# A change to a kernel

A Trainium2 kernel in raw Bass. Each change is traced through the code before it is run; then its result is given, and at the end why.

## The inputs

From the reference program:

~~~python
kernel_name = 'mk_perceiver_d2_seqx_r4_c86b9d'
~~~

The reference program's inputs, by name, type and shape:

~~~text
x: float32 [32, 64, 256]
ctx_768: float32 [32, 256, 192]
mask_BxS2_bk0: bool [32, 256]
L0_xattn_W_q: float32 [256, 512]
L0_xattn_W_k: float32 [192, 512]
L0_xattn_W_v: float32 [192, 512]
L0_xattn_W_o: float32 [512, 256]
L0_xattn_b_o: float32 [256]
L0_attn_wq: float32 [256, 256]
L0_attn_wk_a: float32 [64, 256]
L0_attn_wk_b: float32 [256, 64]
L0_attn_wv_a: float32 [64, 256]
L0_attn_wv_b: float32 [256, 64]
L0_attn_wo: float32 [256, 256]
L0_ffn_weight: float32 [256, 256]
L0_ffn_ln_gamma: float32 [256]
L0_ffn_ln_beta: float32 [256]
L1_xattn_Wq: float32 [256, 256]
L1_xattn_bq: float32 [256]
L1_xattn_Wk: float32 [256, 192]
L1_xattn_bk: float32 [256]
L1_xattn_Wv: float32 [256, 192]
L1_xattn_bv: float32 [256]
L1_xattn_Wo: float32 [256, 256]
L1_xattn_bo: float32 [256]
L1_attn_ln_scale: float32 [256]
L1_attn_ln_bias: float32 [256]
L1_attn_W_hidden: float32 [256, 1024]
L1_attn_b_hidden: float32 [1024]
L1_attn_W_qk: float32 [256, 128]
L1_attn_b_qk: float32 [128]
L1_attn_os_weight: float32 [2, 128]
L1_attn_os_bias: float32 [2, 128]
L1_attn_W_out: float32 [512, 256]
L1_attn_b_out: float32 [256]
L1_ffn_router_w: float32 [160, 256]
L1_ffn_expert_bias: float32 [160]
L1_ffn_w_gate: float32 [160, 128, 256]
L1_ffn_w_down: float32 [160, 256, 128]
L1_ffn_w_gate_shared: float32 [128, 256]
L1_ffn_w_down_shared: float32 [256, 128]
~~~

## The kernel

This version passes the check below. Parts that the changes do not touch are left out, as marked.

~~~python
from contextlib import ExitStack
from math import sqrt
import numpy as np
import concourse.bass as bass
from concourse import mybir
F32 = mybir.dt.float32
I32 = mybir.dt.int32
U32 = mybir.dt.uint32
U8 = mybir.dt.uint8
ALU = mybir.AluOpType
ACT = mybir.ActivationFunctionType
AX = mybir.AxisListType
P = 128
BATCHES, SEQ, DIM = 32, 64, 256
CTX, CDIM = 256, 192
TILES = BATCHES * SEQ // P
H0, D0 = 8, 64
H1, D1 = 16, 16
TOKENS = BATCHES * SEQ
EXPERTS, TOPK, INTER = 160, 8, 128
BLOCKS = -(-((TOKENS * TOPK + EXPERTS * (P - 1)) // P) // 4) * 4
ROWS = BLOCKS * P
PAIRS = TOKENS * TOPK
PAGES = (PAIRS + EXPERTS * (P - 1)) // P
EARLY = 8
PAGE_BITS = 16
WIDE = 272
NEG = -3.4028234663852886e38
class Chain:
    def __init__(self, nc, ctx, eng, name):
        self.eng, self.sem, self.n = eng, ctx.enter_context(nc.semaphore(name)), 0
    def link(self, ins):
        self.n += 1
        ins.then_inc(self.sem, 1)
        self.eng.wait_ge(self.sem, self.n)
    def reset(self):
        if self.n:
            self.eng.sem_clear(self.sem)
        self.n = 0
# ... lines 40 to 53 left out
def bc(ap, axis, n):
    shape = list(ap.shape)
    shape[axis] = n
    return ap.broadcast_to(shape)
def phase2_weights(a, sb):
    loads = []
    def const(dst, src):
        loads.append((dst, src))
    def weights(name, rows, cols, p=P):
        w = sb(name, [p, rows // p, cols])
        const(w[:, :, :], a[name].rearrange("(c p) n -> p c n", p=p))
        return w
    def spread(name, n):
        w = sb(name, [P, n])
        const(w[:, :], bc(a[name].rearrange("(a n) -> a n", a=1), 0, P))
        return w
    def column(name, n):
        w = sb(name, [P, n])
        const(w[:, :], a[name])
        return w
    wf = weights("wf", DIM, DIM)
    wqd, wod = weights("wqd", DIM, DIM), weights("wod", DIM, DIM)
    wka, wkb = weights("wka2", P, DIM), weights("wkb2", P, DIM)
# ... lines 77 to 97 left out
    def __init__(self, nc, sem, name, plan):
        self.name, self.plan = name, plan
        self.sem = {e: sem(f"{name}_{e}") for e in ("pe", "dve", "act", "pool")}
        self.per, self.at = plan.get(name, ({e: 0 for e in self.sem}, {}))
        self.n, self.seen = {}, {}
    def done(self, i, e, ins, event):
        n = self.n.setdefault(i, {k: 0 for k in self.sem})
        n[e] += 1
        assert self.at.get(event, (e, n[e])) == (e, n[e]) and not any(v[e] for k, v in self.n.items() if k > i), (self.name, event, i)
        self.seen[event] = (e, n[e])
        self.plan[self.name] = (n, self.seen)
        ins.then_inc(self.sem[e], 1)
    def wait(self, eng, events, i):
        if i >= 0:
            e, k = max(self.at.get(event, ("pe", 1)) for event in ([events] if isinstance(events, str) else events))
            eng.wait_ge(self.sem[e], i * self.per[e] + k)
def weave(parts):
    due = []
    for start, part in parts:
        due.append([start + next(part), len(due), start, part])
    while due:
        due.sort()
        first = due[0]
        at = next(first[3], None)
        if at is None:
            due.remove(first)
        else:
            first[0] = max(first[0], first[2] + at)
def later_keys(nc, a, G, D, bank, cT, kT, vv, weights, s_ctx):
    pe, act, sp = nc.tensor, nc.scalar, nc.sync
    wka, wkb, wva, wvb, bkd = weights
    def keys_values(i, banks_free=None):
        z = i % 2
        yield -6.24
        G.wait(sp, "v3", i - 2)
        sp.dma_start(cT[z][:, :, :], a["ctx2"][i]).then_inc(s_ctx[z], 16)
        yield 8.64
        pe.wait_ge(s_ctx[z], (i // 2 + 1) * 16)
        if i == 0:
            banks_free()
        for m in range(2):
            D.wait(pe, f"e{4 + m}", i - 1)
            pe.matmul(bank[m][:, :], wka[:, 0, m * P:(m + 1) * P], cT[z][:, 0, :], start=True, stop=False)
        yield 13.06
        for m in range(2):
            r = slice(64 * m, 64 * m + 64)
            G.done(i, "pe", pe.matmul(bank[m][:, :], wkb[r, 0, m * P:(m + 1) * P], cT[z][r, 1, :], start=False, stop=True), f"k{m}")
        for m in range(2):
            yield (1.78, 15.72)[m]
            G.wait(act, f"k{m}", i)
            D.wait(act, "s1", i - 2)
            G.done(i, "act", act.activation(kT[z][:, m, :], bank[m][:, :], ACT.Identity, bias=bkd[:, m:m + 1]), f"k{m}e")
        yield -239.21
        for m in range(2):
            D.wait(pe, f"e{6 + m}", i - 1)
        for t in range(2):
            yield (-151.75, 20.80)[t]
            cols = slice(t * DIM, (t + 1) * DIM)
            for m in range(2):
                q = 2 * m + t
                pe.matmul(bank[2 + m][:, cols], cT[z][:, 0, q * P:(q + 1) * P], wva[:, 0, :], start=True, stop=False)
            for m in range(2):
                q, r = 2 * m + t, slice(64 * m, 64 * m + 64)
                G.done(i, "pe", pe.matmul(bank[2 + m][:, cols], cT[z][r, 1, q * P:(q + 1) * P], wvb[r, 0, :], start=False, stop=True), f"v{q}")
        for m in range(2):
            yield (21.90, -289.55)[m]
            G.wait(act, f"v{2 * m + 1}", i)
            D.wait(act, "pv", i - 2)
            G.done(i, "act", act.copy(vv[z][:, 2 * m:2 * m + 2, :], bank[2 + m][:, :].rearrange("p (c n) -> p c n", c=2)), f"v{m}e")
    return keys_values
def phase2(nc, a, turns, keys_values, routes, rings, sem, bank, X, XN, ident, small, dchain, pool_waits, resident, kT, vv, qs, qb, bg2, sc):
# ... lines 169 to 172 left out
    with ph:
        def sb(name, shape, dt=F32):
            return ph.enter_context(nc.sbuf_tensor(name, shape, dt))
        def pair(name, shape, dt=F32):
            return [sb(f"{name}{z}", shape, dt) for z in range(2)]
# ... lines 178 to 213 left out
        before = pair("before", [P, EXPERTS])
# ... lines 215 to 237 left out
        pe.wait_ge(s_max, 2)
        pe.matmul(bank[7][:, 0:1], ones[0:1, 0, :], sc[0:1, 3:4], start=True, stop=True).then_inc(s_max, 1)
        dve.wait_ge(s_max, 3)
        link(dve.tensor_copy(sc[:, 2:3], bank[7][:, 0:1]))
# ... lines 242 to 250 left out
        C, D, E, F, R, G = turns
        V, W, Y = (Count(nc, sem, n) for n in ("common_turn", "common_up", "common_down"))
        def halves(b):
            return b[:, 0:2 * P].rearrange("p (c n) -> p c n", c=2)
        def mean_var(S, i, st, x, name, scale=1.0, shift=1e-5):
            link(dve.bn_stats(st[:, 0:6], x))
            link(dve.bn_aggr(st[:, 6:8], st[:, 0:6]))
            S.done(i, "dve", dve.tensor_scalar(st[:, 8:9], st[:, 7:8], scale, shift, ALU.mult, ALU.add), name)
        def power(st):
            return pool.tensor_tensor(st[:, 9:10], st[:, 8:9], small[:, 0:1], ALU.pow)
# ... lines 261 to 564 left out
        def grow(j):
            R.wait(pool, "spot", j)
            R.wait(pool, "ids", j - 1)
            pool.tensor_scalar(grown[:, 0, :], need[:, :], float(P), None, ALU.mult)
            step(pool.tensor_tensor(grown[:, 1, :], need[:, :], fresh[:, 1, :], ALU.mult))
            pool.tensor_tensor(room[:, :], room[:, :], grown[:, 0, :], ALU.add)
            pool.tensor_tensor(lift[:, :], lift[:, :], grown[:, 0, :], ALU.add)
            R.done(j, "pool", pool.tensor_tensor(origin[:, :], origin[:, :], grown[:, 1, :], ALU.add), "grown")
        def stage_f(j):
# ... lines 574 to 643 left out
            for k in range(TOPK):
                yield (47.60, -147.38, -265.62, -402.66, -929.45, -425.55, -194.73, -197.20)[k]
                R.wait(pool, "ids", j)
                pool.indirect_dma_start(out=xs_d, out_offset=bass.IndirectOffsetOnAxis(ap=slot_id[z][:, k:k + 1], axis=0),
                                        in_=xw[z][:, k, :], in_offset=None, bounds_check=last_row, oob_is_err=False).then_inc(s_rows[z], 16)
            if j == TILES - 1:
                grow(j)
        def first_weights():
            yield -20.90
            sp.wait_ge(s_rows[0], 16 * TOPK)
            with nc.allow_non_contiguous_dma(reason="one word of each page"):
                sp.dma_start(todo_row[0:1, 0:EARLY], page_words(xs_d)[0:1, 0:EARLY, :].rearrange("p q o -> p (q o)")).then_inc(s_todo, 16)
            sp.wait_ge(s_todo, 16)
            D.wait(sp, "pv", TILES - 1)
            for r in range(EARLY):
                load_weights(sp, a, todo_row, r, w[r], s_w[r])
        def common_in():
            for n in range(TILES // 2):
                yield 1.60 * n
                if n == 0:
                    D.wait(sp, [f"pT{u}" for u in range(8)], TILES - 1)
                V.wait(sp, "pe", n - 3)
                for z in range(2):
                    sp.wait_ge(s_xf[z], (n + 1) * 16)
                sp.dma_start(ex[:, 5 + n % 3, :].rearrange("p (g n) -> p g n", g=2), xf_d.rearrange("(q g p) n -> q p g n", g=2, p=P)[n]).then_inc(s_common[n % 3], 16)
# ... lines 669 to 682 left out
        def common_up():
            for n in range(TILES // 2):
                yield 2.20 * n
                V.wait(pe, "act", n)
                W.wait(pe, "act", n - 2)
                for c in range(2):
                    last = pe.matmul(bank[2 + n % 2][:, 0:DIM], wgs[:, c, :], ex[:, n % 2, c * DIM:(c + 1) * DIM], start=(c == 0), stop=(c == 1))
                W.done("pe", last)
                W.wait(act, "pe", n)
                Y.wait(act, "pe", n - 2)
                W.done("act", act.activation(ex[:, 4, n % 2 * DIM:n % 2 * DIM + DIM], bank[2 + n % 2][:, 0:DIM], ACT.Silu))
        def common_down():
            for n in range(TILES // 2):
                yield 2.20 * n
                if n == 0:
                    D.wait(pe, "norm", TILES - 1)
                    E.wait(pe, ("x4", "x5"), TILES - 1)
                W.wait(pe, "act", n)
                Y.wait(pe, "dve", n - 3)
                for z in range(2):
                    at = n % 2 * DIM + z * P
                    last = pe.matmul(bank[4 + n % 3][:, z * DIM:(z + 1) * DIM], ex[:, 4, at:at + P], wds[:, 0, :], start=True, stop=True)
                Y.done("pe", last)
        def common_out():
            for n in range(TILES // 2):
                yield 2.20 * n
                Y.wait(dve, "pe", n)
                Y.done("dve", dve.tensor_tensor(X[:, 2 * n:2 * n + 2, :], bank[4 + n % 3][:, :].rearrange("p (g n) -> p g n", g=2), X[:, 2 * n:2 * n + 2, :], ALU.add))
# ... lines 711 to 722 left out
    def __init__(self, nc, sem, name):
        self.sem = {e: sem(f"{name}_{e}") for e in ("pe", "dve", "act")}
    def done(self, e, ins):
        ins.then_inc(self.sem[e], 1)
    def wait(self, eng, e, b):
        if b >= 0:
            eng.wait_ge(self.sem[e], b + 1)
def page_words(xs_d):
    return xs_d.rearrange("(q p) w -> p q w", p=P)[:, :, DIM + 1:DIM + 2]
def load_weights(sp, a, todo_row, q, dst, s_w):
    e = sp.value_load(todo_row[0:1, q:q + 1].bitcast(U32))
    sp.dma_start(dst, a["wexp"][bass.ds(e, 1)].rearrange("a p n -> (a p) n"), bounds_check="skip_entire_dma").then_inc(s_w, 16)
def experts(nc, a, sem, bank, ident, todo_row, xs_d, y_d, X, tops, rates, spots, wts, spare, rings, dchain, out):
    pe, dve, act, pool, sp = nc.tensor, nc.vector, nc.scalar, nc.gpsimd, nc.sync
    DEEP = 8
    UP, DOWN, AHEAD, STRIDE, WEIGHED = 2, 4, 6, 87, 12
    DOUBLES = 16
    ex, pT, xw, slot_id, w, xgT, h, s_rows, s_todo, s_w = rings
    ph = ExitStack()
    with ph:
        xg = ph.enter_context(nc.sbuf_tensor("xg", [P, DOUBLES, 2, WIDE], F32))
        y = ph.enter_context(nc.sbuf_tensor("y", [P, DEEP, DIM], F32))
        zw = ph.enter_context(nc.sbuf_tensor("zw", [P, TILES, TOPK], F32))
        total = ph.enter_context(nc.sbuf_tensor("total", [P, 4, TILES], F32))
        junk = ph.enter_context(nc.sbuf_tensor("junk", [P, 2, EXPERTS], F32))
# ... lines 748 to 753 left out
        T, U, D = (Count(nc, sem, n) for n in ("turn", "up", "down"))
# ... lines 755 to 759 left out
        def load(b):
            z = b % DEEP
            D.wait(sp, "pe", b - DEEP)
            load_weights(sp, a, todo_row, 2 * steps[b // 2] + b % 2, w[z], s_w[z])
        def load_rows(d):
            gone = d - DOUBLES
            if gone >= 0:
                T.wait(act, "pe", 2 * gone + 1)
                b = 2 * gone + 1
                act.wait_ge(s_y[b % DEEP], (b // DEEP + 1) * 16)
            act.dma_start(xg[:, d % DOUBLES, :, :], doubles[steps[d]]).then_inc(s_g[d % DOUBLES], 16)
        def turn(b):
            z, bk = b % DEEP, bank[b % 4]
            d = b // 2
            pe.wait_ge(s_g[d % DOUBLES], (d // DOUBLES + 1) * 16)
            T.wait(pe, "dve", b - 4)
            for c in range(2):
                last = pe.transpose(bk[:, c * P:(c + 1) * P], xg[:, d % DOUBLES, b % 2, c * P:(c + 1) * P], ident[:, :])
            T.done("pe", last)
            T.wait(dve, "pe", b)
            U.wait(dve, "pe", b - DEEP)
            T.done("dve", dve.tensor_copy(xgT[z][:, :, :], bk[:, 0:2 * P].rearrange("p (c n) -> p c n", c=2)))
        def up(b):
            z, bk = b % DEEP, bank[4 + b % 2]
            pe.wait_ge(s_w[z], (b // DEEP + 1) * 16)
            T.wait(pe, "dve", b)
            U.wait(pe, "act", b - 2)
            for c in range(2):
                last = pe.matmul(bk[:, 0:P], w[z][:, c * P:(c + 1) * P], xgT[z][:, c, :], start=(c == 0), stop=(c == 1))
            U.done("pe", last)
            U.wait(act, "pe", b)
            D.wait(act, "pe", b - DEEP)
            U.done("act", act.activation(h[z][:, :], bk[:, 0:P], ACT.Silu))
        def down(b):
# ... lines 794 to 803 left out
            pool.indirect_dma_start(out=y_d, out_offset=bass.IndirectOffsetOnAxis(ap=who, axis=0), in_=y[:, z, :],
                                    in_offset=None, bounds_check=last_pair, oob_is_err=False).then_inc(s_y[z], 16)
        def weigh(b):
            t, k = divmod(b, WEIGHED)
# ... lines 808 to 824 left out
        def spread(n):
            if n == 0:
                act.wait_ge(s_wts, 1)
            t, k = diags[n // TOPK], n % TOPK
            act.activation(diag[n], ident[:, :], ACT.Copy, scale=wts[:, t, k:k + 1]).then_inc(s_diag, 1)
# ... lines 830 to 853 left out
        RING = len(g)
# ... lines 855 to 875 left out
        for t in diags:
# ... lines 877 to 881 left out
            for k in range(TOPK):
                last = pe.matmul(bk[:, 0:DIM], diag[n * TOPK + k], g[t % RING][:, k, :], start=False, stop=(k == TOPK - 1))
            last.then_inc(s_mix, 1)
        pairs = [t for t in range(TILES) if sums[t] == "d"]
        for i in range(0, len(pairs), 2):
            for k in range(TOPK):
                for z in range(2):
                    t = pairs[i + z]
                    if k == 0:
# ... lines 891 to 893 left out
                        prev = X[:, t, :]
                    else:
                        dve.wait_ge(s_sum[z], i // 2 * TOPK + k)
                        prev = y[:, 2 * ((i + z) % 4) + (k - 1) % 2, :]
# ... lines 898 to 900 left out
        for t in range(TILES):
            n = place[t]
            if sums[t] == "p":
                act.wait_ge(s_mix, n + 1)
                act.copy(X[:, t, :], bank[n % 4][:, 0:DIM]).then_inc(s_copy, 1)
                act.wait_ge(s_copy, n + 1)
                act.dma_start(outs[t], X[:, t, :]).then_inc(s_out, 16)
            else:
                act.wait_ge(s_sum[n % 2], (n // 2 + 1) * TOPK)
                act.dma_start(outs[t], y[:, 2 * (n % 4) + (TOPK - 1) % 2, :]).then_inc(s_o[n % 4], 16)
# ... lines 911 to 913 left out
def phase1_weights(a, sb):
    groups = {"k": [], "q": [], "m": [], "v": [], "o": []}
    def load(group, name, shape, dst, src):
        buf = sb(name, shape)
        groups[group].append((dst(buf), src))
        return buf
    whole = lambda w: w[:, :]
    wka = load("k", "wk0a", [P, 512], whole, a["wk0a"])
    wkb = load("k", "wk0b", [P, 512], whole, a["wk0b"])
    wq = load("q", "wq0", [P, 2, 512], lambda w: w[:, :, :], a["wq0"].rearrange("(c p) n -> p c n", p=P))
    bo = load("m", "bo0", [P, DIM], whole, bc(a["bo0"].rearrange("(a n) -> a n", a=1), 0, P))
# ... lines 925 to 932 left out
    groups["o"].append((wraw[:, 0:2, :], a["wqs"].rearrange("(c p) n -> p c n", p=P)))
    groups["o"].append((wraw[0:64, 2, :], a["wkb"]))
    wlb = load("o", "wlb", [P, DIM], lambda w: w[64:128, :], a["wvb"])
    wla = load("o", "wla", [P, 2, P], lambda w: w[:, :, 0:64], a["wka"].rearrange("(c p) n -> p c n", p=P))
    groups["o"].append((wla[:, :, 64:128], a["wva"].rearrange("(c p) n -> p c n", p=P)))
    wos = load("o", "wos", [P, 2, DIM], lambda w: w[:, :, :], a["wos"].rearrange("(c p) n -> p c n", p=P))
    gam = load("o", "gam", [P, DIM], whole, bc(a["gam"].rearrange("(a n) -> a n", a=1), 0, P))
    bet = load("o", "bet", [P, DIM], whole, bc(a["bet"].rearrange("(a n) -> a n", a=1), 0, P))
    rope = load("o", "rope", [P, 2 * P], whole, bc(a["c_rope"], 0, P))
    return (wka, wkb, wq, bo, mk, wva, wvb, wo, wraw, wlb, wla, wos, gam, bet, rope, pTB), groups
def phase1(nc, a, plan, keys_values, sem, bank, X, XN, ident, head, small, dchain, resident, loads, prepared, sc, amaxes, xs_d):
    pe, dve, act, pool, sp = nc.tensor, nc.vector, nc.scalar, nc.gpsimd, nc.sync
    ph = ExitStack()
    with ph:
        def sb(name, shape, dt=F32):
            return ph.enter_context(nc.sbuf_tensor(name, shape, dt))
        def pair(name, shape, dt=F32):
            return [sb(f"{name}{z}", shape, dt) for z in range(2)]
        (wka, wkb, wq, bo, mk, wva, wvb, wo, wraw, wlb, wla, wos, gam, bet, rope, pTB), groups = phase1_weights(a, sb)
        tern, wf, wod = resident[0], resident[1], resident[3]
        bqd, bvd, bod, bg, bqk, cones = (resident[k] for k in (8, 10, 11, 16, 18, 28))
# ... lines 954 to 956 left out
        idle = sb("idle", [1, 2])
        cT = pair("cT1", [P, 2, 512])
        kT, cN = pair("kTA", [P, 4, 512]), pair("cNA", [P, 4, CDIM])
        stA = sb("stA", [P, 16])
        xnA = sb("xnA", [P, DIM])
# ... lines 962 to 967 left out
        pT = sb("pTA", [P, 4, 2, 2, P])
        low, high = pair("mixlow", [P, 2, 256]), pair("mixhigh", [P, 4, 2, 64])
        oT = sb("oTA", [P, 4, P])
        x1 = pair("x1", [P, DIM])
# ... lines 972 to 983 left out
        oTB = sb("oTB", [P, 2, P])
        t3 = sb("t3", [P, 2, DIM])
        s_setup, s_id, s_clear, s_load = sem("s_setup"), sem("s_id"), sem("s_clear"), sem("s_load")
        s_first, s_others = sem("s_first_x"), sem("s_other_x")
# ... lines 988 to 994 left out
        def fetch(queue, group):
            for dst, src in groups[group]:
                queue.dma_start(dst, src).then_inc(s_group[group], 16)
        def fetched(eng, group):
            eng.wait_ge(s_group[group], 16 * len(groups[group]))
# ... lines 1000 to 1007 left out
        for p in range(2):
            pool.memset(high[p][:, :, :, :], 0.0).then_inc(s_setup, 1)
        pool.memset(zeros[:, 0:DIM], 0.0).then_inc(s_setup, 1)
        pool.memset(zeros[:, DIM:DIM + 1].bitcast(U32), PAIRS).then_inc(s_setup, 1)
        pool.memset(zeros[:, DIM + 1:WIDE].bitcast(U32), EXPERTS).then_inc(s_setup, 1)
        for e in (dve, act, pool):
            e.wait_ge(s_setup, 7)
        K, Q, A, B = (Turns(nc, sem, n, plan) for n in ("K", "Q", "A", "B"))
        def mean_var(S, i, st, x, name, scale=1.0, shift=1e-5):
            link(dve.bn_stats(st[:, 0:6], x))
            link(dve.bn_aggr(st[:, 6:8], st[:, 0:6]))
            S.done(i, "dve", dve.tensor_scalar(st[:, 8:9], st[:, 7:8], scale, shift, ALU.mult, ALU.add), name)
        def power(st):
            return pool.tensor_tensor(st[:, 9:10], st[:, 8:9], small[:, 0:1], ALU.pow)
        def keys(i):
            z = i % 2
            yield -287.91
            K.wait(sp, "k3", i - 2)
            sp.dma_start(cT[z][:, :, :], a["ctx2"][i]).then_inc(s_ctx[z], 16)
            A.wait(sp, ("low0", "low1"), i - 2)
            sp.dma_start(cN[z][:, :, :], a["ctxn"][i]).then_inc(s_nat[z], 16)
            if i == 0:
                fetch(sp, "v")
                fetch(sp, "o")
                sp.dma_start(X[:, 1:TILES, :], xs[:, 1:TILES, :]).then_inc(s_others, 16)
            if i == 1:
                for dst, src in loads:
                    sp.dma_start(dst, src).then_inc(s_load, 16)
            for p in range(2):
                yield (8.91, -208.03)[p]
                if p == 0:
                    if i == 0:
                        fetched(pe, "k")
                    pe.wait_ge(s_ctx[z], (i // 2 + 1) * 16)
                for m in (2 * p, 2 * p + 1):
                    A.wait(pe, f"{('low', 'high')[m % 2]}{p}e", i - 1)
                    pe.matmul(bank[m][:, :], wka[:, m * P:(m + 1) * P], cT[z][:, 0, :], start=True, stop=False)
            for p in range(2):
                yield (15.24, -17.35)[p]
                for m in (2 * p, 2 * p + 1):
                    r = slice(64 * (m % 2), 64 * (m % 2) + 64)
                    K.done(i, "pe", pe.matmul(bank[m][:, :], wkb[r, m * P:(m + 1) * P], cT[z][r, 1, :], start=False, stop=True), f"k{m}")
        def keys_out(i):
            z = i % 2
            for m in range(4):
                yield (17.12, -13.34, 20.53, -44.59)[m]
                K.wait(act, f"k{m}", i)
                A.wait(act, "s1", i - 2)
                K.done(i, "act", act.copy(kT[z][:, m, :], bank[m][:, :]), f"k{m}e")
        def queries(i):
            z = i % 2
            yield 9.89
            if i == 0:
                dve.wait_ge(s_first, 16)
                pool.wait_ge(s_first, 16)
            if i == 1:
                dve.wait_ge(s_others, 16)
                pool.wait_ge(s_others, 16)
            mean_var(Q, i, stA, X[:, i, :], "var")
            yield -641.07
            Q.wait(pool, "var", i)
            Q.done(i, "pool", power(stA), "rstd")
            yield -113.64
            Q.wait(dve, "rstd", i)
            Q.wait(dve, "xnT", i - 1)
            Q.done(i, "dve", dve.tensor_scalar(xnA[:, :], X[:, i, :], stA[:, 6:7], stA[:, 9:10], ALU.subtract, ALU.mult), "xn")
            yield -560.85
            if i == 0:
                fetched(pool, "m")
                fetched(dve, "m")
            A.wait(pool, "x1", i - 2)
            Q.done(i, "pool", pool.tensor_tensor(xb[z][:, :], X[:, i, :], bo[:, :], ALU.add), "xb")
            dve.tensor_scalar(mb[:, :], mk[:, i, :], 1.0, -NEG, ALU.subtract, ALU.mult)
            yield -52.07
            Q.wait(pe, "xn", i)
            A.wait(pe, "pT2e", i - 1)
            if i == 0:
                pe.wait_ge(s_id, 16)
            for c in range(2):
                last = pe.transpose(bank[4][:, c * P:(c + 1) * P], xnA[:, c * P:(c + 1) * P], ident[:, :])
            Q.done(i, "pe", last, "xnT")
            yield 13.62
            Q.wait(act, "xnT", i)
            Q.wait(act, "q", i - 1)
            Q.done(i, "act", act.copy(xT[:, :, :], bank[4][:, 0:2 * P].rearrange("p (c n) -> p c n", c=2)), "xT")
            yield -43.15
            if i == 0:
                fetched(pe, "q")
            Q.wait(pe, "xT", i)
            for m in range(4):
                for c in range(2):
                    last = pe.matmul(bank[4][:, m * P:(m + 1) * P], wq[:, c, m * P:(m + 1) * P], xT[:, c, :], start=(c == 0), stop=(c == 1))
            Q.done(i, "pe", last, "q")
            yield 3.78
            Q.wait(act, "q", i)
            A.wait(act, "s1", i - 1)
            Q.done(i, "act", act.copy(qT[:, :, :], bank[4][:, :].rearrange("p (m n) -> p m n", m=4)), "qT")
        def unit(i, j):
            yield (24.05, 25.92, 26.68, 31.27)[j]
# ... lines 1107 to 1126 left out
            yield (27.28, 30.19, 32.08, 33.98)[j]
            A.wait(pool, f"rec{j}", i)
            A.done(i, "pool", pool.tensor_tensor(sm[:, j, :, :], sm[:, j, :, :], bc(rec[:, 2 * j:2 * j + 2].rearrange("p (n o) -> p n o", o=1), 2, 256),
                                                 ALU.mult), f"nrm{j}")
            yield (27.58, 30.49, 32.38, 34.28)[j]
            A.wait(pe, f"nrm{j}", i)
            if j == 0:
                Q.wait(pe, "qT", i)
            elif j == 1:
                A.wait(pe, "x1", i - 1)
            else:
                A.wait(pe, f"pT{j - 2}e", i)
            for n in range(2):
                for c in range(2):
                    at = (2 * n + c) * P
                    last = pe.transpose(bank[4 + j % 2][:, at:at + P], sm[:, j, n, c * P:(c + 1) * P], ident[:, :])
            A.done(i, "pe", last, f"pT{j}")
            yield (-259.75, -51.49, -143.84, -189.52)[j]
            eng, en, copy = ((dve, "dve", dve.tensor_copy), (act, "act", act.copy))[j % 2]
            A.wait(eng, f"pT{j}", i)
            A.wait(eng, ("low0", "low1")[j // 2], i - 1)
            A.done(i, en, copy(pT[:, j, :, :, :].rearrange("p n c q -> p (n c q)"), bank[4 + j % 2][:, :]), f"pT{j}e")
        def attend(i):
            z = i % 2
            for p in range(2):
                yield (18.38, 20.41)[p]
                Q.wait(pe, "qT", i)
                for m in (2 * p, 2 * p + 1):
                    K.wait(pe, f"k{m}e", i)
                for n in range(2):
                    m = 2 * p + n
                    for b in range(2):
                        for g in range(2):
                            rows = slice(64 * g, 64 * g + 64)
                            last = pe.matmul(bank[2 * p + g][64 * b:64 * b + 64, 256 * n:256 * n + 256], qT[rows, m, 64 * b:64 * b + 64],
                                             kT[z][rows, m, 256 * b:256 * b + 256], start=True, stop=True)
                A.done(i, "pe", last, f"s{p}")
        def blend(i, p):
            z = i % 2
            yield (38.10, 41.03)[p]
            for j in (2 * p, 2 * p + 1):
                A.wait(pe, f"pT{j}e", i)
            pe.wait_ge(s_nat[z], (i // 2 + 1) * 16)
            rows = pT[:, 2 * p:2 * p + 2, :, :, :].rearrange("p j n c q -> p (j n) c q")
            for b in range(2):
                for c in range(2):
                    pe.matmul(bank[2 * p][:, 256 * b:256 * b + 256].rearrange("p (h q) -> p h q", h=4), cN[z][:, 2 * b + c, 0:P],
                              rows[:, :, c, 64 * b:64 * b + 64], start=(c == 0), stop=(c == 1))
            for c in range(2):
                for b in range(2):
                    last = pe.matmul(bank[2 * p + 1][64 * b:64 * b + 64, 0:256].rearrange("p (h q) -> p h q", h=4), cN[z][:, 2 * b + c, P:CDIM],
                                     rows[:, :, c, 64 * b:64 * b + 64], start=(c == 0), stop=(c == 1))
            A.done(i, "pe", last, f"low{p}")
            yield (39.30, 42.10)[p]
            A.wait(act, f"low{p}", i)
            A.wait(act, f"head{p}", i - 1)
            A.done(i, "act", act.copy(low[p][:, :, :], bank[2 * p][:, :].rearrange("p (b n) -> p b n", b=2)), f"low{p}e")
            yield (39.30, 42.10)[p]
            A.wait(dve, f"low{p}", i)
            A.wait(dve, f"head{p}", i - 1)
            for b in range(2):
                r = slice(64 * b, 64 * b + 64)
                last = dve.tensor_copy(high[p][r, :, b, :], bank[2 * p + 1][r, 0:256].rearrange("p (h q) -> p h q", h=4))
            A.done(i, "dve", last, f"high{p}e")
            yield (40.60, 43.40)[p]
            if i == 0:
                fetched(pe, "v")
            A.wait(pe, f"low{p}e", i)
            A.wait(pe, f"high{p}e", i)
            A.wait(pe, "pT3e", i)
            for n in range(2):
                for c in range(2):
                    for g in range(2):
                        k, m = 2 * g + n, 2 * p + n
                        cols = slice(D0 * (2 * m + g), D0 * (2 * m + g) + D0)
                        dst = bank[5][64 * g:64 * g + 64, m * P:(m + 1) * P].rearrange("p (b q) -> p b q", b=2)
                        last = pe.matmul(dst, (wva, wvb)[c][:, cols], low[p][:, :, 64 * k:64 * k + 64] if c == 0 else high[p][:, k, :, :],
                                         start=(c == 0), stop=(c == 1))
            A.done(i, "pe", last, f"head{p}")
        def gather(i):
            z = i % 2
            yield 45.00
            A.wait(act, ("head0", "head1"), i)
            A.wait(act, "yp", i - 1)
            A.done(i, "act", act.copy(oT[:, :, :], bank[5][:, :].rearrange("p (m n) -> p m n", m=4)), "oTe")
            yield -21.24
            if i == 0:
                fetched(pe, "o")
            A.wait(pe, "oTe", i)
            for m in range(4):
# ... lines 1217 to 1222 left out
        def latent(i):
# ... lines 1224 to 1242 left out
            B.wait(act, "qk", i - 1)
            B.done(i, "act", act.copy(xTB[:, :, :], bank[6][:, 0:2 * P].rearrange("p (c n) -> p c n", c=2)), "xT")
            yield -244.51
            B.wait(pe, "xT", i)
# ... lines 1247 to 1259 left out
            B.wait(act, "v", i - 1)
            B.done(i, "act", act.copy(lat[:, :], bank[7][:, 0:P]), "late")
            yield -150.07
            B.wait(pe, "late", i)
            for m in range(2):
                last = pe.matmul(bank[6][:, 256 + m * P:256 + (m + 1) * P], wlb[0:64, m * P:(m + 1) * P], lat[0:64, :], start=True, stop=True)
            B.done(i, "pe", last, "qk")
            wv = wlb[64:128, :].rearrange("p (u h d) -> p h u d", u=8, h=2)
            for b in range(2):
                for h in range(2):
                    last = pe.matmul(bank[7][64 * h:64 * h + 64, b * P:(b + 1) * P].rearrange("p (u d) -> p u d", u=8), lat[64:128, 64 * b:64 * b + 64],
                                     wv[:, h, :, :], start=True, stop=True)
            B.done(i, "pe", last, "v")
            yield 34.65
# ... lines 1274 to 1291 left out
        def half(i, f):
            yield (38.72, 39.32)[f]
            for c in (2 * f, 2 * f + 1):
# ... lines 1295 to 1298 left out
                for m in range(2):
                    for b in range(2):
                        at = 256 * f + P * m
                        last = pe.matmul(bank[6 + c % 2][64 * b:64 * b + 64, at:at + P], qTB[rows, m, 64 * b:64 * b + 64],
                                         kx[rows, m, b, :, :].rearrange("p h n -> p (h n)"), start=True, stop=True)
                B.done(i, "pe", last, f"s{c}")
            for c in (2 * f, 2 * f + 1):
                yield (-348.73, -70.43, 32.36, -233.36)[c]
                src = bank[6 + c % 2][:, 256 * f:256 * f + 256].rearrange("p (h n) -> p h n", h=4)
                B.wait(dve, f"s{c}", i)
                link(dve.tensor_reduce(negm[:, c, :], src, AX.X, ALU.max, negate=True))
                B.wait(dve, f"pT{f}", i - 1)
                B.done(i, "dve", dve.tensor_tensor(pB[:, c, :].rearrange("p (h n) -> p h n", h=4), src,
# ... lines 1312 to 1329 left out
            B.wait(act, "pv", i - 1)
            B.done(i, "act", act.copy(pTB[:, 4 * f:4 * f + 4, :], bank[6 + f][:, :].rearrange("p (n q) -> p n q", n=4)), f"pT{f}e")
        def project(i):
            z = i % 2
# ... lines 1334 to 1345 left out
            for m in range(2):
                for b in range(2):
                    for c in range(4):
                        u, n = 4 * m + c, 4 * (c // 2) + 2 * (c % 2) + m
                        last = pe.matmul(bank[6][32 * c:32 * c + 32, P * m + 64 * b:P * m + 64 * b + 64], vx[:, b, u, :],
                                         pTB[:, n, 64 * b:64 * b + 64], start=True, stop=True)
            B.done(i, "pe", last, "pv")
            B.wait(pe, "recx", i)
# ... lines 1354 to 1358 left out
            B.wait(act, "ot", i - 1)
            B.done(i, "act", act.copy(recT[:, :], bank[7][:, 0:DIM]), "recTe")
            yield -156.31
            B.wait(dve, "pv", i)
# ... lines 1363 to 1379 left out
            yield -272.43
            link(dve.scalar_tensor_tensor(out=t3[:, 0, :], in0=X[:, i, :], scalar=stB[:, 6:7], in1=gam[:, :], op0=ALU.subtract, op1=ALU.mult))
            yield -263.40
            B.wait(dve, "rstd3", i)
            link(dve.scalar_tensor_tensor(out=XN[:, i, :], in0=t3[:, 0, :], scalar=stB[:, 9:10], in1=bet[:, :], op0=ALU.mult, op1=ALU.add))
            B.done(i, "dve", dve.tensor_reduce(amaxes[:, i:i + 1], XN[:, i, :], AX.X, ALU.max, apply_absolute_value=True), "xn3")
        def clearing():
            for i in range(TILES):
                yield 28.0 * i
                if i == 0:
                    act.wait_ge(s_setup, 7)
                act.dma_start(spaces[i], bc(zeros[:, :].rearrange("p (q m) -> p q m", q=1), 1, BLOCKS // TILES)).then_inc(s_clear, 16)
        def rotate():
            yield -19.74
            fetched(dve, "o")
            cos, sin = rope[:, 0:P], rope[:, P:2 * P]
            for dst, src, np_ in ((wqs[:, 0, :], wraw[:, 0, :], P), (wqs[:, 1, :], wraw[:, 1, :], P), (wlb[0:64, :], wraw[0:64, 2, :], 64)):
                yield 114.24
                s4 = src.rearrange("p (n t) -> p t n", t=2)
                d4 = dst.rearrange("p (n t) -> p t n", t=2)
                tmp, tmp2 = t3[0:np_, 0, 0:P], t3[0:np_, 0, P:2 * P]
                dve.tensor_tensor(tmp, s4[:, 1, :], sin[0:np_], ALU.mult)
                link(dve.tensor_tensor(tmp2, s4[:, 0, :], cos[0:np_], ALU.mult))
                dve.tensor_tensor(d4[:, 0, :], tmp2, tmp, ALU.subtract)
                tmp, tmp2 = t3[0:np_, 1, 0:P], t3[0:np_, 1, P:2 * P]
                dve.tensor_tensor(tmp, s4[:, 0, :], sin[0:np_], ALU.mult)
                link(dve.tensor_tensor(tmp2, s4[:, 1, :], cos[0:np_], ALU.mult))
                link(dve.tensor_tensor(d4[:, 1, :], tmp2, tmp, ALU.add))
            dve.memset(idle[:, 1:2], 0.0).then_inc(s_rot, 1)
        def prepare():
            yield -7.07
            for e in (dve, pe):
                e.wait_ge(s_load, 16 * len(loads))
            dve.tensor_reduce(sc[:, 0:1], wf[:, :, :], AX.XY, ALU.add, apply_absolute_value=True).then_inc(s_prep, 1)
            dve.tensor_scalar(bqd[:, :], bqd[:, :], 0.25, None, ALU.mult).then_inc(s_prep, 1)
            dve.tensor_scalar(bqk[:, :], bqk[:, :], 0.5, None, ALU.mult)
            dve.tensor_scalar(qs[:, :], head[:, :], 0.25, None, ALU.mult)
            dve.tensor_scalar(bg2[:, :], bg[:, :], 0.5, None, ALU.mult)
            for c in range(2):
                last = dve.tensor_scalar(both[:, c, :], cones[:, 0, :], bvd[:, c:c + 1], None, ALU.mult)
            last.then_inc(s_prep, 1)
            yield -383.52
            B.wait(pe, "x2", 0)
            pe.wait_ge(s_prep, 3)
            pe.matmul(bank[7][:, 256:257], cones[:, 0, :], sc[:, 0:1], start=True, stop=True)
            for c in range(2):
                last = pe.matmul(bank[7][:, 0:DIM], both[:, c, :], wod[:, c, :], start=(c == 0), stop=(c == 1))
            last.then_inc(s_prep, 1)
            yield -5.73
            dve.wait_ge(s_prep, 4)
            link(dve.tensor_scalar(sc[:, 1:2], bank[7][:, 256:257], 1.0 / (DIM * DIM), None, ALU.mult))
            dve.tensor_tensor(bod[:, :], bank[7][:, 0:DIM], bod[:, :], ALU.add).then_inc(s_prep, 1)
            yield -489.28
            link(dve.tensor_scalar(sc[:, 5:6], sc[:, 1:2], 1e-5, None, ALU.add))
            link(dve.reciprocal(sc[:, 6:7], sc[:, 5:6]))
            for m in range(2):
                dve.tensor_scalar(qb[:, m, :], head[:, :], bqd[:, m:m + 1], None, ALU.mult)
            yield -0.43
            link(dve.tensor_scalar(wtmp[:, :, :], wf[:, :, :], sc[:, 6:7], None, ALU.mult))
            link(dve.tensor_scalar(tern[:, :, :], wtmp[:, :, :], 0.5, None, ALU.is_gt))
            yield -244.21
            link(dve.tensor_scalar(wtmp[:, :, :], wtmp[:, :, :], -0.5, None, ALU.is_lt))
            link(dve.tensor_tensor(tern[:, :, :], tern[:, :, :], wtmp[:, :, :], ALU.subtract))
        def banks_free():
            for q in range(4):
                A.wait(pe, f"{('low', 'high')[q % 2]}{q // 2}e", TILES - 1)
        period = 33.66
        parts = [(564.85, keys_values(0, banks_free)), (40.00, clearing()), (-96.69, rotate()), (85.08, prepare())]
        for i in range(TILES):
            at = i * period
            parts += [(at, keys(i)), (at, keys_out(i)), (at, queries(i)), (at, attend(i)), (at, gather(i)), (at, blend(i, 0)), (at, blend(i, 1)), (at + 25.40, latent(i)), (at + 25.40, project(i))]
            parts += [(at, unit(i, j)) for j in range(4)] + [(at + 25.70, half(i, f)) for f in range(2)]
        weave(parts)
        B.wait(dve, "xn3", TILES - 1)
        dve.tensor_reduce(sc[:, 7:8], amaxes[:, :], AX.X, ALU.max).then_inc(s_prep, 1)
        pe.wait_ge(s_prep, 6)
        sp.wait_ge(s_clear, 16 * TILES)
        dchain.reset()
    nc.all_engine_barrier()
def program(nc, a, out, plan):
    ctx = ExitStack()
    with ctx:
        dve, pool = nc.vector, nc.gpsimd
        def sb(name, shape, dt=F32):
            return ctx.enter_context(nc.sbuf_tensor(name, shape, dt))
        bank = [ctx.enter_context(nc.psum_tensor(f"bank{k}", [P, 512], F32)) for k in range(8)]
        def sem(name):
            return ctx.enter_context(nc.semaphore(name))
        X = sb("X", [P, TILES, DIM])
        XN = sb("XN", [P, TILES, DIM])
        amaxes = sb("amaxes", [P, TILES])
        ident = sb("ident", [P, P])
        head = sb("head", [P, 2])
# ... lines 1473 to 1477 left out
        xs_d = nc.dram_tensor("xs_d", (ROWS, WIDE), F32, kind="Internal").ap()
        xf_d = nc.dram_tensor("xf_d", (TOKENS, DIM), F32, kind="Internal").ap()
        y_d = nc.dram_tensor("y_d", (PAIRS, DIM), F32, kind="Internal").ap()
# ... lines 1481 to 1483 left out
        turns = [Turns(nc, sem, n, plan) for n in "CDEFRG"]
        cT, kT, vv = [sb("cT20", [P, 2, 512])], [sb("kTC0", [P, 2, 512])], [sb("vvC0", [P, 4, DIM])]
        keys_values = later_keys(nc, a, turns[5], turns[1], bank, cT, kT, vv, resident[4:8] + resident[9:10], [sem(f"s_ctx2{z}") for z in range(2)])
        phase1(nc, a, plan, keys_values, sem, bank, X, XN, ident, head, small, dchain, resident, loads, prepared, sc, amaxes, xs_d)
        cT.append(sb("cT21", [P, 2, 512]))
        kT.append(sb("kTC1", [P, 2, 512]))
        vv.append(sb("vvC1", [P, 4, DIM]))
        tops, spots = sb("tops", [P, TILES, TOPK]), sb("spots", [P, TILES, EXPERTS])
# ... lines 1492 to 1499 left out
        phase2(nc, a, turns, keys_values, (tops, rates, spots, todo_row, xs_d, xf_d), rings, sem, bank, X, XN, ident, small, dchain, pool_waits, resident,
               kT, vv, *prepared[0:3], sc)
        spare = [buf.rearrange("p m n -> p (m n)") for buf in (cT[0][:, :, :], cT[1][:, :, :], kT[0][:, :, :], kT[1][:, :, :], vv[0][:, :, :], vv[1][:, :, :])]
        experts(nc, a, sem, bank, ident, todo_row, xs_d, y_d, X, tops, rates, spots, wts, spare, rings, dchain, out)
def lay_out(i):
    c = np.ascontiguousarray
    t = lambda k: c(np.asarray(i[k]).T)
    keys = np.asarray(i["ctx_768"]).reshape(TILES, 512, CDIM).transpose(0, 2, 1)
    d = {
        "x": np.asarray(i["x"]).reshape(TILES, P, DIM),
        "ctx2": c(np.stack([keys[:, 0:P], np.concatenate([keys[:, P:], keys[:, P:]], axis=1)], axis=2)),
        "ctxn": c(np.asarray(i["ctx_768"]).reshape(TILES, 4, P, CDIM).transpose(0, 2, 1, 3)),
        "mask": np.asarray(i["mask_BxS2_bk0"]).reshape(TILES, 512),
        "wq0": np.asarray(i["L0_xattn_W_q"]),
        "wo0": np.asarray(i["L0_xattn_W_o"]), "bo0": np.asarray(i["L0_xattn_b_o"]),
        "wqs": t("L0_attn_wq"), "wka": t("L0_attn_wk_a"), "wkb": t("L0_attn_wk_b"), "wva": t("L0_attn_wv_a"),
        "wvb": t("L0_attn_wv_b"), "wos": t("L0_attn_wo"),
        "gam": np.asarray(i["L0_ffn_ln_gamma"]), "bet": np.asarray(i["L0_ffn_ln_beta"]),
# ... lines 1518 to 1540 left out
def kernel(**inputs):
    import concourse.bacc as bacc
    from concourse.bass_utils import run_bass_kernel_spmd
    arrays = lay_out(inputs)
    plan = {}
    for _ in range(2):
        nc = bacc.Bacc("TRN2", target_bir_lowering=False, num_devices=1)
        a = {n: nc.dram_tensor(f"in_{n}", v.shape, mybir.dt.from_np(v.dtype), kind="ExternalInput").ap() for n, v in arrays.items()}
        out = nc.dram_tensor("out", (TOKENS, DIM), F32, kind="ExternalOutput").ap()
        program(nc, a, out, plan)
    r = run_bass_kernel_spmd(nc, [{f"in_{n}": v for n, v in arrays.items()}], core_ids=[0])
    return r.results[0]["out"].reshape(BATCHES, SEQ, DIM)
~~~

## The check

Each version is built for the chip and then run in the instruction-level simulator with its race detector on. The run must end, and the outputs must be finite and agree with the reference within bounds. A version can fail by a data race, a semaphore race, a deadlock, NaN or inf, wrong values, a read of memory that it has not written, or a refusal by the build. The simulator fills memory that was never written with NaN and refuses most reads of bytes that still belong to an earlier tile. The race detector takes semaphore waits and drains, with what follows from them, as order. Queue order serves between TensorE's matmuls and transposes, except in the row-tile case below; on another engine it does not order a compute instruction's write after an earlier compute instruction's read, whatever the distance. It also counts as data races, when nothing orders them, two engines on one PSUM bank and 32-partition quadrant, reads included; two matmuls from different row tiles of one tiling mode into one bank and quadrant; and two Pool instructions in which different Q7 cores both read or both write the same 16 partitions, the cores being counted from each operand's start partition. A wait on an engine's compute instruction covers its earlier compute instructions. Most reads of SBUF or PSUM bytes last written under another tensor's name are refused, padding included.

## Change 1, to the kernel above

~~~diff
--- before.py
+++ after.py
@@ -1034,26 +1034,28 @@
                 for dst, src in loads:
                     sp.dma_start(dst, src).then_inc(s_load, 16)
             for p in range(2):
-                yield (8.91, -208.03)[p]
+                yield (8.91, 13.50)[p]
                 if p == 0:
                     if i == 0:
                         fetched(pe, "k")
                     pe.wait_ge(s_ctx[z], (i // 2 + 1) * 16)
                 for m in (2 * p, 2 * p + 1):
-                    A.wait(pe, f"{('low', 'high')[m % 2]}{p}e", i - 1)
-                    pe.matmul(bank[m][:, :], wka[:, m * P:(m + 1) * P], cT[z][:, 0, :], start=True, stop=False)
-            for p in range(2):
-                yield (15.24, -17.35)[p]
+                    if p == 0:
+                        A.wait(pe, f"t{m}", i - 1)
+                    else:
+                        K.wait(pe, f"k{m - 2}e", i)
+                    pe.matmul(bank[m % 2][:, :], wka[:, m * P:(m + 1) * P], cT[z][:, 0, :], start=True, stop=False)
+                yield (11.00, 16.00)[p]
                 for m in (2 * p, 2 * p + 1):
                     r = slice(64 * (m % 2), 64 * (m % 2) + 64)
-                    K.done(i, "pe", pe.matmul(bank[m][:, :], wkb[r, m * P:(m + 1) * P], cT[z][r, 1, :], start=False, stop=True), f"k{m}")
+                    K.done(i, "pe", pe.matmul(bank[m % 2][:, :], wkb[r, m * P:(m + 1) * P], cT[z][r, 1, :], start=False, stop=True), f"k{m}")
         def keys_out(i):
             z = i % 2
             for m in range(4):
-                yield (17.12, -13.34, 20.53, -44.59)[m]
+                yield (11.10, -13.34, 16.10, -44.59)[m]
                 K.wait(act, f"k{m}", i)
                 A.wait(act, "s1", i - 2)
-                K.done(i, "act", act.copy(kT[z][:, m, :], bank[m][:, :]), f"k{m}e")
+                K.done(i, "act", act.copy(kT[z][:, m, :], bank[m % 2][:, :]), f"k{m}e")
         def queries(i):
             z = i % 2
             yield 9.89
@@ -1151,8 +1153,12 @@
             for p in range(2):
                 yield (18.38, 20.41)[p]
                 Q.wait(pe, "qT", i)
-                for m in (2 * p, 2 * p + 1):
-                    K.wait(pe, f"k{m}e", i)
+                if p == 0:
+                    for m in range(4):
+                        K.wait(pe, f"k{m}e", i)
+                else:
+                    A.wait(pe, "low1e", i - 1)
+                    A.wait(pe, "high1e", i - 1)
                 for n in range(2):
                     m = 2 * p + n
                     for b in range(2):
@@ -1166,27 +1172,32 @@
             yield (38.10, 41.03)[p]
             for j in (2 * p, 2 * p + 1):
                 A.wait(pe, f"pT{j}e", i)
+            if p == 0:
+                A.wait(pe, ("t2", "t3"), i)
+            else:
+                A.wait(pe, "low0e", i)
+                A.wait(pe, "high0e", i)
             pe.wait_ge(s_nat[z], (i // 2 + 1) * 16)
             rows = pT[:, 2 * p:2 * p + 2, :, :, :].rearrange("p j n c q -> p (j n) c q")
             for b in range(2):
                 for c in range(2):
-                    pe.matmul(bank[2 * p][:, 256 * b:256 * b + 256].rearrange("p (h q) -> p h q", h=4), cN[z][:, 2 * b + c, 0:P],
+                    pe.matmul(bank[2][:, 256 * b:256 * b + 256].rearrange("p (h q) -> p h q", h=4), cN[z][:, 2 * b + c, 0:P],
                               rows[:, :, c, 64 * b:64 * b + 64], start=(c == 0), stop=(c == 1))
             for c in range(2):
                 for b in range(2):
-                    last = pe.matmul(bank[2 * p + 1][64 * b:64 * b + 64, 0:256].rearrange("p (h q) -> p h q", h=4), cN[z][:, 2 * b + c, P:CDIM],
+                    last = pe.matmul(bank[3][64 * b:64 * b + 64, 256 * p:256 * p + 256].rearrange("p (h q) -> p h q", h=4), cN[z][:, 2 * b + c, P:CDIM],
                                      rows[:, :, c, 64 * b:64 * b + 64], start=(c == 0), stop=(c == 1))
             A.done(i, "pe", last, f"low{p}")
             yield (39.30, 42.10)[p]
             A.wait(act, f"low{p}", i)
             A.wait(act, f"head{p}", i - 1)
-            A.done(i, "act", act.copy(low[p][:, :, :], bank[2 * p][:, :].rearrange("p (b n) -> p b n", b=2)), f"low{p}e")
+            A.done(i, "act", act.copy(low[p][:, :, :], bank[2][:, :].rearrange("p (b n) -> p b n", b=2)), f"low{p}e")
             yield (39.30, 42.10)[p]
             A.wait(dve, f"low{p}", i)
             A.wait(dve, f"head{p}", i - 1)
             for b in range(2):
                 r = slice(64 * b, 64 * b + 64)
-                last = dve.tensor_copy(high[p][r, :, b, :], bank[2 * p + 1][r, 0:256].rearrange("p (h q) -> p h q", h=4))
+                last = dve.tensor_copy(high[p][r, :, b, :], bank[3][r, 256 * p:256 * p + 256].rearrange("p (h q) -> p h q", h=4))
             A.done(i, "dve", last, f"high{p}e")
             yield (40.60, 43.40)[p]
             if i == 0:
@@ -1441,8 +1452,9 @@
             link(dve.tensor_scalar(wtmp[:, :, :], wtmp[:, :, :], -0.5, None, ALU.is_lt))
             link(dve.tensor_tensor(tern[:, :, :], tern[:, :, :], wtmp[:, :, :], ALU.subtract))
         def banks_free():
-            for q in range(4):
-                A.wait(pe, f"{('low', 'high')[q % 2]}{q // 2}e", TILES - 1)
+            A.wait(pe, ("t0", "t1"), TILES - 1)
+            A.wait(pe, ("low1e", "low0e"), TILES - 1)
+            A.wait(pe, "high1e", TILES - 1)
         period = 33.66
         parts = [(564.85, keys_values(0, banks_free)), (40.00, clearing()), (-96.69, rotate()), (85.08, prepare())]
         for i in range(TILES):
~~~

### Trace

1. Hunks in order.
   - `keys`: matmuls for m=0..3 go to `bank[m % 2]` instead of `bank[m]`. The waits on `low/high…e` of i-1 become `A t0/t1` of i-1 (p=0) and `K k0e/k1e` of i (p=1). Yields become 8.91, 11.00, 13.50, 16.00.
   - `keys_out`: reads `bank[m % 2]`, at 11.10, 11.10, 16.10, 16.10.
   - `attend`: p=0 waits for k0e..k3e; p=1 waits for low1e and high1e of i-1. Its banks stay 2p+g.
   - `blend`: low goes to bank 2. High goes to bank 3, columns 256p..256p+255. New waits are t2/t3 for p=0 and low0e/high0e for p=1.
   - The blend copies read banks 2 and 3. `banks_free` waits for t0/t1, low1e/low0e and high1e of turn 15.
   - No buffer, shape or semaphore is added.

2. Issue order from `weave`. An entry's time is the running maximum of its yields plus its start. For turn i, relative to 33.66·i:
   - PE opens m=0,1 at 8.91 and closes them at 11.00. ACT copies k0e at 11.10, and k1e also at 11.10, because -13.34 cannot move it back.
   - PE opens m=2,3 at 13.50 and closes at 16.00. ACT copies both at 16.10. Attend follows at 18.38 and 20.41.
   - Every K wait therefore targets an earlier-issued instruction. K counts keep their order on both engines, pe k0,k1,k2,k3 and act k0e..k3e, so the assert in `done` holds with the recorded plan.

3. Can the p=1 opening overwrite keys 0 and 1? `K.wait(pe, f"k{m - 2}e", i)` precedes each start matmul: m=2 waits for k0e before bank 0, and m=3 waits for k1e before bank 1. The plan gives (act,1) and (act,2), so turn 0 waits for 1 and 2, and turn 7 for 29 and 30. ACT reads bank 0 only after k0. Closed.

4. Bank 0/1 across turns. Scores s0 of turn i-1 sit in banks 0 and 1. The readers' lines in `unit` are partly left out, so the meaning of `t{j}` is not fully printed. Is the overwrite ordered without it?
   - PE issues pT3 of i-1 at 34.28, before keys(i) at 33.66+8.91=42.57 on the same scale. pT0..pT3 wait for nrm0..nrm3, and these wait for rec0..rec3, the normalisation of the finished softmax.
   - PE has thus already waited for the softmax that consumed banks 0 to 3. Should a name miss the plan, `at.get` gives the harmless ("pe",1), and the order still stands.
   - Keys of turn i-1 were copied before s0 of i-1. Closed for turns 1, 8 and 15; turn 0 has no earlier score.

5. Attend. p=0 writes banks 0 and 1, last read by k2e and k3e; all four k-copies are waited for. p=1 reads `kT` rows for m=2,3, covered by the same earlier PE waits. It writes banks 2 and 3, last read by the low1 copy on ACT and the high1 copy on DVE of i-1; both are waited for separately. Those copies are issued at 42.10-33.66=8.44, ahead of 20.41, so no cycle forms. At i=0 the wait is skipped and no blend precedes it.

6. Blend p=0 at 38.10 writes banks 2 and 3 over s1. A tuple wait takes the maximum of (engine, count), which would be weak if t2 and t3 were on different engines. pT2 and pT3, issued on PE at 32.38 and 34.28, already follow the softmax of units 2 and 3, so this gap closes too.

7. Blend p=1 at 41.03 reuses bank 2 in full and the other half of bank 3. ACT reads bank 2 for low0e, and DVE reads bank 3 for high0e, both issued at 39.30. Different columns of one bank would still collide, but `A.wait(pe, "low0e", i)` and `A.wait(pe, "high0e", i)` stand before the writes. At 42.10 ACT and DVE read different banks.

8. Accumulation bits. The Trainium skill's PSUM page says a starting matmul clears the whole bank on the written quadrants.
   - In `keys`, the groups left open between 8.91 and 11.00, and between 13.50 and 16.00, are one per bank. Does another matmul enter banks 0 or 1 in those windows? Blend no longer does. Attend(i-1) lies at -15.28 and -13.25. Queries use bank 4, heads bank 5, and the printed latent work banks 6 and 7. None does.
   - The high groups interleave b=0 (partitions 0-63) and b=1 (64-127), which are different quadrants. The low groups run c=0,1 back to back per b. p=1's start clears only bits of p=0's finished data.

9. Row tiles. The closing keys matmul uses rows 64·(m%2) with bank m%2: m=0,2 put row tile 0 in bank 0, and m=1,3 put row tile 64 in bank 1. Attend p=0 puts rows 64g in bank g, the same pairing; p=1 uses banks 2+g. `keys_values` uses rows 64·m with bank m. No two row tiles of one mode meet in one bank unsynchronised there.

10. Operands. The output `bank[3][64b:64b+64, 256p:256p+256]` is 1 KiB at offset 0 or 1024 of a 2 KiB bank. The DVE copy reads the same columns of the same partitions, 256 elements as (4,64), which were written before `low{p}`.

11. Removed waits. Keys(i) no longer wait for low/high of i-1. The `low` and `high` buffers are protected by waits for `head{p}` of i-1 on ACT and DVE, and the head matmuls still wait for low{p}e and high{p}e. `cT` is held by k3 and `cN` by the low waits; both are intact.

12. Handover to phase 2. `keys_values(0)` reaches PE at 564.85+8.64=573.49. Banks 0 and 1 were last read by t0/t1 of turn 15, and bank 2 by low1e. Both entries of ("low1e","low0e") are on ACT, so the maximum is low1e; high1e covers bank 3. low1e is issued at 504.90+42.10=547.00, before the wait. The value matmuls into banks 2 and 3 come later on PE. Closed.

13. The parts left out of `unit`, `gather`, `latent` and `half` are not judged. The wait on x1 before pT1 agrees with the projection being in bank 5. The riskiest new access is blend p=1 writing the second half of bank 3 while DVE may read the first; `A.wait(pe, "high0e", i)` closes it. All new waits point backwards in issue order, so no deadlock follows. The forecast is a pass.

Verdict before the run: it passes the check (chance of passing: 90 in 100).

### Result

The version passed the check.

## Why change 1 passed

A near version deadlocked:

~~~text
DeadlockException: Deadlock detected!
simulate(): machine quiescent with 42 timeline(s) still parked — deadlock:
  core 0 I-117: parked on SemWait { wait: SyncWait { sync_type: semaphore, id: 145, ant_name: Some("K_pe"), wait_mode: sem_ge_imm, wait_value: Some(4), wait_reg: None }, receive_overhead_ns: 0 }
  core 0 I-150: parked on SemWait { wait: SyncWait { sync_type: semaphore, id: 147, ant_name: Some("K_act"), wait_mode: sem_ge_imm, wait_value: Some(1), wait_reg: None }, receive_overhead_ns: 29 }
  core 0 I-173: parked on SemWait { wait: SyncWait { sync_type: semaphore, id: 149, ant_name: Some("Q_pe"), wait_mode: sem_ge_imm, wait_value: Some(1), wait_reg: None }, receive_overhead_ns: 8 }
[cut]
~~~

From that version to this one:

~~~diff
--- before.py
+++ after.py
@@ -1035,5 +1035,5 @@
                     sp.dma_start(dst, src).then_inc(s_load, 16)
             for p in range(2):
-                yield (8.91, -208.03)[p]
+                yield (8.91, 13.50)[p]
                 if p == 0:
                     if i == 0:
@@ -1046,6 +1046,5 @@
                         K.wait(pe, f"k{m - 2}e", i)
                     pe.matmul(bank[m % 2][:, :], wka[:, m * P:(m + 1) * P], cT[z][:, 0, :], start=True, stop=False)
-            for p in range(2):
-                yield (15.24, -17.35)[p]
+                yield (11.00, 16.00)[p]
                 for m in (2 * p, 2 * p + 1):
                     r = slice(64 * (m % 2), 64 * (m % 2) + 64)
@@ -1054,5 +1053,5 @@
             z = i % 2
             for m in range(4):
-                yield (17.12, -13.34, 20.53, -44.59)[m]
+                yield (11.10, -13.34, 16.10, -44.59)[m]
                 K.wait(act, f"k{m}", i)
                 A.wait(act, "s1", i - 2)
~~~

It holds because PE closes keys 0 and 1 before it waits for their copies. `K.wait(pe, f"k{m - 2}e", i)` stands before the opening of m=2. That copy needs `k0`, which the closing matmul signals. In this version that matmul follows `yield (11.00, 16.00)[p]` inside the same p loop, and the opening of m=2 comes at 13.50. ACT copies at 11.10, ahead of `xT` and `qT` at 13.62.

The near version has a second `for p in range(2):` and closes at 15.24. Its -208.03 leaves both openings at 8.91, so PE waits for `k0e` while the matmul giving `k0` sits behind it on the same queue. "K_act" value 1 is likely that PE wait. "K_pe" value 4 is likely the SP wait for `k3` of turn 0, and "Q_pe" value 1 a wait for `xnT`, whose transposes PE issues at 9.89.

The copy times matter too. At 17.12 the copy of `k0` would stand behind ACT's wait for `q`, while PE at 13.50 would stand before the `q` matmuls: also a cycle (not run).

The rule comes from the code, where each engine issues its list in order, and the message bears it out.

The trace in hindsight. The forecast was right. Step 2 decided it, with steps 3 and 13: closing at 11.00, copies at 11.10, opening at 13.50, and every new printed wait pointing backwards. One sentence of step 2 is false as written: `K.wait(sp, "k3", i - 2)` is a K wait that SP's list receives long before PE issues that `k3` (33.66·i - 287.91 against 33.66·(i - 2) + 16.00), so not every K wait targets an earlier-issued instruction. The sentence holds for the printed K waits of PE and ACT, and the SP wait is unchanged and does no harm here. Step 2 did not name ACT's `qT` copy at 13.62, the instruction that makes 11.10 matter. The choice of `high0e` as the riskiest line passes over the wait the near version broke. Steps 4, 6 and 12 rest on left-out softmax lines in `unit` for `t0` to `t3`, and step 13 on the unseen projection. The pass settles those orders for the simulator; it says nothing by itself about the chip.

To carry over. When two PSUM groups come to share a bank, check that the engine waiting for the first group's copy has already issued the matmul which that copy awaits. Check also that nothing ahead of the copy on its own queue awaits a later instruction of the blocked engine.
